# A change to a kernel

A Trainium2 kernel in raw Bass. Each change is traced through the code before it is run; then its result is given, and at the end why.

## The inputs

From the reference program:

~~~python
kernel_name = 'mk_gnn_preln_d1_gnn_r8_10062d'
_drawn_inputs = setup_inputs
def setup_inputs(seed: int=0):
    np.random.seed(seed)
    _w = jnp.asarray
    def _rec_inputs():
        import jax
        import jax.numpy as jnp
        _gk = jax.random.key(seed)
        x = -0.0003713 + 1 * jax.random.normal(jax.random.fold_in(_gk, 1), (6250, 256), jnp.float32)
        _s = jax.random.randint(jax.random.fold_in(_gk, 2), (50000,), 0, 6250, jnp.int32)
        _d = jax.random.randint(jax.random.fold_in(_gk, 3), (50000,), 0, 6250, jnp.int32)
        _loop = jnp.arange(6250, dtype=jnp.int32)
        src = jnp.concatenate([_s, _d, _loop])
        dst = jnp.concatenate([_d, _s, _loop])
        _o = jnp.argsort(dst, stable=True)
        src = src[_o]
        dst = dst[_o]
        edge_attr_96 = -4.21973e-05 + 0.999841 * jax.random.normal(jax.random.fold_in(_gk, 12), (106250, 96), jnp.float32)
        return (x, src, dst, edge_attr_96)
    x, src, dst, edge_attr_96 = _rec_inputs()
    def _L0_gnn_setup():
        import jax, jax.numpy as jnp
        import numpy as np
        N_NODES = 6250
        N_EDGES = 100000
        EDGE_F = 96
        NODE_F = 256
        GLOB_F = 64
        HIDDEN = 1024
        N_GRAPHS = 8
        MLP_IN = NODE_F + 3 * EDGE_F + GLOB_F
        key = jax.random.key(seed)
        ks = jax.random.split(key, 9)
        x = jax.random.normal(ks[0], (N_NODES, NODE_F), dtype=jnp.float32)
        edge_attr = jax.random.normal(ks[1], (N_EDGES, EDGE_F), dtype=jnp.float32)
        u = jax.random.normal(ks[2], (N_GRAPHS, GLOB_F), dtype=jnp.float32)
        W1 = jax.random.normal(ks[3], (MLP_IN, HIDDEN), dtype=jnp.float32) * (1.0 / np.sqrt(MLP_IN))
        b1 = jax.random.normal(ks[4], (HIDDEN,), dtype=jnp.float32) * 0.01
        W2 = jax.random.normal(ks[5], (HIDDEN, NODE_F), dtype=jnp.float32) * (1.0 / np.sqrt(HIDDEN))
        b2 = jax.random.normal(ks[6], (NODE_F,), dtype=jnp.float32) * 0.01
        edge_index = jax.random.randint(ks[7], (2, N_EDGES), 0, N_NODES, dtype=jnp.int64 if jax.config.jax_enable_x64 else jnp.int32)
        batch = jnp.sort(jax.random.randint(ks[8], (N_NODES,), 0, N_GRAPHS, dtype=jnp.int32))
        return {'x': x, 'edge_attr': edge_attr, 'u': u, 'W1': W1, 'b1': b1, 'W2': W2, 'b2': b2, 'edge_index': edge_index, 'batch': batch}
    _L0_gnn_all = _L0_gnn_setup()
    _L0_gnn_in = {k: v for k, v in _L0_gnn_all.items() if k in ('u', 'W1', 'b1', 'W2', 'b2')}
    del _L0_gnn_all
    return {'x': x, 'src': src, 'dst': dst, 'edge_attr_96': edge_attr_96, 'L0_gnn_u': _L0_gnn_in['u'], 'L0_gnn_W1': _L0_gnn_in['W1'], 'L0_gnn_b1': _L0_gnn_in['b1'], 'L0_gnn_W2': _L0_gnn_in['W2'], 'L0_gnn_b2': _L0_gnn_in['b2']}
def setup_inputs(seed=0):
    import zlib
    import numpy as np
    out = dict(_drawn_inputs(seed))
    spreads = {}
    factors = {'L0_gnn_b1': 8.0, 'L0_gnn_b2': 8.0}
    for name, (base, spread) in spreads.items():
        noise = np.random.default_rng([zlib.crc32(name.encode()), seed]).standard_normal(out[name].shape)
        drawn = base * np.exp(spread * noise) if base else spread * noise
        out[name] = jnp.asarray(drawn.astype(out[name].dtype))
    for name, factor in factors.items():
        out[name] = (out[name] * factor).astype(out[name].dtype)
    return out
~~~

## The kernel

This version passes the check below. Parts that the changes do not touch are left out, as marked.

~~~python
import itertools
import concourse.bass as bass
from concourse import mybir
P = 128
def gnn_block(nc, x, dst, edge, u, W1, b1, W2, b2, out):
    f32, f32r, i32, bf16 = mybir.dt.float32, mybir.dt.float32r, mybir.dt.int32, mybir.dt.bfloat16
    ALU, ACT, AX = mybir.AluOpType, mybir.ActivationFunctionType, mybir.AxisListType
    N, D = x.shape
    NE, F = edge.shape
    G = u.shape[1]
    H = W1.shape[1]
    HC = H // P
    K = D + 3 * F
    assert K + G == W1.shape[0]
    KC = K // P
    KR = K - KC * P
    CAT = KC * P + 3 * KR
    FMAX = 3.3895e38
    EPS = 1e-5
    PER = -(-N // P)
    TWICE = PER * P - N
    LOW = [2, 2, 5, 5, 8, 8, 9, 9, 10, 10, 10, 10, 10, 10, 11, 11, 12, 12, 12, 12, 13, 13, 13, 13, 14, 14, 14, 14, 15, 15, 15, 15,
           15, 15, 15, 15, 16, 16, 16, 16, 17, 17, 17, 17, 18, 18, 18, 18, 20]
    CAP = [15, 15, 15, 15, 16, 16, 17, 17, 17, 17, 17, 17, 18, 18, 19, 19, 19, 19, 19, 19, 20, 20, 20, 20, 21, 21, 21, 21, 22, 22,
           22, 22, 23, 23, 24, 24, 24, 24, 25, 25, 27, 27, 28, 28, 29, 31, 32, 35, 40]
    assert len(LOW) == len(CAP) == PER
    BATCHES = [[(4, 5)], [(6, 7)], [(8, 9), (44,)], [(10, 11), (45,)], [(12, 13), (46,)], [(14, 15), (47,)], [(16, 17), (48,)],
               [(18, 19), (42, 43)], [(20, 21), (40, 41)], [(22, 23), (38, 39)], [(24, 25), (36, 37)], [(26, 27), (34, 35)],
               [(28, 29), (32, 33)], [(0, 1), (2, 3)], [(30, 31)]]
    NB = len(BATCHES)
    NCH = NB * HC
    groups, tiles = [], []
    g_of, t_of = [], []
    for b, gs in enumerate(BATCHES):
# ... lines 35 to 37 left out
        for g in gs:
            lo, hi = LOW[g[0]], CAP[g[0]]
            assert all(LOW[i] == lo and CAP[i] == hi for i in g) and list(g) == list(range(g[0], g[0] + len(g)))
            groups.append((g[0], len(g), lo, hi - lo, k, len(tiles)))
            tiles.extend(g)
            k += len(g)
    assert sorted(tiles) == list(range(PER)) and len(tiles) == PER
    NG = len(groups)
    assert all(len(gs) <= 2 for gs in BATCHES)
    ELL, ES = 56, 26
    assert all(n * (k1 + k2) <= ELL and n * k2 <= ES for _, n, k1, k2, _, _ in groups)
    MASKED = 4
    assert all(k2 <= k1 or a < MASKED for a, _, k1, k2, _, _ in groups)
    KM = max(k2 for _, _, _, k2, _, _ in groups)
    XS = 4
    WARM = 26
    def width(b):
        return len(t_of[b])
    def before_in_slot(b, k):
        older = [c for c in range(b) if width(c) > k]
        return t_of[older[-1]][k] if older else None
    SC = 850
    SR = NE // SC
    STEP = 50
    SPR = SC // STEP
    NS = NE // STEP
    assert SR * SC == NE and SR <= P and SPR * STEP == SC and NS * STEP == NE
    WIN = 21 * STEP
    MEAN = NE // N
    def part(q):
        w = 160 if q <= 8 else 232 if q <= 24 else 304
        return max(0, MEAN * q + STEP // 2 - w // 2), w
    assert max(sum(part(q)) for q in range(PER + 1)) <= WIN
    ON_ACT = list(range(1, 45, 2))
    ON_DVE = [q for q in range(PER + 1) if q not in ON_ACT]
    ROW = 250
    NROW = NE // ROW
    assert NROW * ROW == NE
    def sbuf(name, shape, dt=f32):
        return nc.alloc_sbuf_tensor(name, shape, dt)
    w1h, w1l = sbuf("w1h", [P, KC, H], f32r), sbuf("w1l", [P, KC, H], f32r)
    w1r = sbuf("w1r", [3 * KR, H], f32r)
    w2h, w2l = sbuf("w2h", [P, HC, D], f32r), sbuf("w2l", [P, HC, D], f32r)
    b1e = sbuf("b1e", [P, HC])
    b2b = sbuf("b2b", [P, D])
    inh = [sbuf(f"inh{i}", [P, KC, 4 * P], f32r) for i in range(2)]
    inl = [sbuf(f"inl{i}", [P, KC, 4 * P], f32r) for i in range(2)]
    inr = [sbuf(f"inr{i}", [3 * KR, 4 * P], f32r) for i in range(2)]
    hff = sbuf("hff", [P, 2 * 4 * P])
    hf = [hff[:, i * 4 * P:(i + 1) * 4 * P] for i in range(2)]
# ... lines 88 to 91 left out
    SLOT = (ELL + ES) * F
# ... lines 93 to 95 left out
    mk = sbuf("mk", [P, PER, KM])
# ... lines 97 to 115 left out
    raw1r = hff[:, 0:H]
    raw2 = xrf[:, 2 * 4 * D:4 * 4 * D].rearrange("p (c d) -> p c d", d=D)
# ... lines 118 to 141 left out
    def psum(name, shape):
        return nc.alloc_psum_tensor(name, shape, f32)
# ... lines 144 to 146 left out
    S = nc.alloc_semaphore
    consts, seam_free = S("consts"), S("seam_free")
    sd_in, seam_in, dstp_in, w1a_in, w1b_in, w1r_in, w2_in, c_in, win_in = (S(n) for n in
        ("sd_in", "seam_in", "dstp_in", "w1a_in", "w1b_in", "w1r_in", "w2_in", "c_in", "win_in"))
    coarse, counted, row_ready = S("coarse"), S("counted"), S("row_ready")
    thr_ready, act_counts, dve_counts = S("thr_ready"), S("act_counts"), S("dve_counts")
    w_hi, w_lo, w_pool, bias_ps, bias_set = S("w_hi"), S("w_lo"), S("w_pool"), S("bias_ps"), S("bias_set")
    e_step, warm_up = S("e_step"), S("warm_up")
    idx_ready, mask_ready, bad_ready, bad_ps, bad_step, flag_ready = (S(n) for n in
        ("idx_ready", "mask_ready", "bad_ready", "bad_ps", "bad_step", "flag_ready"))
    dve_step, dve_turn, mb_step, t1_step = S("dve_step"), S("dve_turn"), S("mb_step"), S("t1_step")
# ... lines 158 to 160 left out
    masked, tree_done = S("masked"), S("tree_done")
# ... lines 162 to 168 left out
    dstp = nc.dram_tensor("dstp", [NS + WIN // STEP, STEP], i32, kind="Internal").ap()
    gsum = nc.dram_tensor("gsum", [N, F], f32, kind="Internal").ap()
    gmax = nc.dram_tensor("gmax", [N, F], f32, kind="Internal").ap()
    gcnt = nc.dram_tensor("gcnt", [N, 1], f32, kind="Internal").ap()
    dst_row = dst.rearrange("(r c) -> r c", c=ROW)
    dst_sd = dst.rearrange("(r c) -> r c", c=SC)
    XUSES = [[b for b in range(NB) if b % XS == i] for i in range(XS)]
    def xs_count(b):
        return 16 * sum(width(c) for c in range(b + 1) if c % XS == b % XS)
    def ell_count(g):
        return 32 * sum(groups[c][1] for c in range(g + 1) if c % 2 == g % 2)
    def evac_count(b, bank=1):
        return sum((width(c) + 1) // 2 for c in range(b)) + min(bank + 1, (width(b) + 1) // 2)
    def ybank(b, j):
        return yps[b % 2 * 2 + j // 2]
    def ks(j):
        return slice(j * P, (j + 1) * P)
    EARLY = 8
    assert max(BATCHES[0][0] + BATCHES[1][0]) < EARLY and min(BATCHES[0][0] + BATCHES[1][0]) >= MASKED
    assert width(0) == width(1) == 2 and len(groups) > 2 and g_of[1] == [1]
    def trans_at(b, k):
        return HC - 1 if b == 1 else (2, 3, 5, 6)[k]
    def trans_bank(b, k):
        return yps[2 + b] if b < 2 and k == 1 else tps
    with nc.Block() as block:
        @block.sync
        def _(sp):
# ... lines 196 to 203 left out
            for r in range(3):
                sp.dma_start(raw1r[r * KR:(r + 1) * KR, :], W1[KC * P:K, :]).then_inc(w1r_in, 16)
            sp.dma_start(raw2, W2.rearrange("(c p) d -> p c d", p=P)).then_inc(w2_in, 16)
            sp.dma_start(w1u, W1[K:K + G, :]).then_inc(c_in, 16)
            sp.dma_start(u0[:, :], u[0:1, :].rearrange("a g -> g a"), allow_slow_non_contiguous=True).then_inc(c_in, 16)
            sp.dma_start(b1c[:, :], b1.rearrange("(c p) -> p c", p=P), allow_slow_non_contiguous=True).then_inc(c_in, 16)
            sp.dma_start(b2b[:, :], b2.rearrange("(a d) -> a d", a=1).broadcast_to([P, D])).then_inc(c_in, 16)
            sp.wait_ge(flag_ready, 1)
            general = sp.value_load(flag[0:1, 0:1], min_val=0, max_val=1)
# ... lines 213 to 224 left out
        def _(pool):
# ... lines 226 to 250 left out
            pool.wait_ge(w1a_in, 16)
            pool.tensor_copy(w1h[:, 0:2, :], raw1[0]).then_inc(w_pool, 1)
            pool.wait_ge(w_pool, 1)
            pool.tensor_tensor(out=w1l[:, 0:2, :], in0=raw1[0], in1=w1h[:, 0:2, :], op=ALU.subtract).then_inc(w_pool, 1)
            def gather_x(b, ks_):
                if b >= XS and ks_[0] == 0:
                    pool.wait_ge(stored[b % XS], xs_count(b - XS))
                for k in ks_:
                    i = tiles[t_of[b][k]]
                    pool.indirect_dma_start(out=xr[:, b % XS, k, :], out_offset=None, in_=x,
                                            in_offset=bass.IndirectOffsetOnAxis(ap=nid[:, i:i + 1], axis=0)).then_inc(x_in[b % XS], 16)
            def gather_edges(g, idx, lo, kk):
                a, n, k1, k2, _, _ = groups[g]
                for j in range(n):
                    at = (j * (k1 + k2) + lo) * F
                    pool.indirect_dma_start(out=ell[g % 2][:, at:at + kk * F], out_offset=None, in_=edge,
                                            in_offset=bass.IndirectOffsetOnAxis(ap=idx[:, a + j:a + j + 1], axis=0)).then_inc(ell_in[g % 2], 16)
            def gather_group(g):
                _, _, k1, k2, _, _ = groups[g]
                if g >= 2:
                    pool.wait_ge(tree_done, g - 1)
                gather_edges(g, idx1, 0, k1)
                gather_edges(g, idx2, k1, k2)
            def scatter(b):
                for k, t in enumerate(t_of[b]):
                    i = tiles[t]
                    pool.wait_ge(evac_done, evac_count(b, k // 2))
                    pool.indirect_dma_start(out=out, out_offset=bass.IndirectOffsetOnAxis(ap=oidx[:, i:i + 1], axis=0),
                                            in_=xr[:, b % XS, k, :], in_offset=None,
                                            bounds_check=N - 1, oob_is_err=False).then_inc(stored[b % XS], 16)
            pool.wait_ge(idx_ready, 1)
            gather_x(0, [0])
            pool.wait_ge(idx_ready, 2)
            gather_edges(0, idx1, 0, groups[0][2])
            pool.wait_ge(idx_ready, 3)
            gather_edges(0, idx2, groups[0][2], groups[0][3])
            gather_x(0, list(range(1, width(0))))
            pool.wait_ge(flag_ready, 1)
            general = pool.value_load(flag[0:1, 0:1], min_val=0, max_val=1)
            def gather_general(g):
                a, n, _, _, _, _ = groups[g]
                with pool.If(general > 0):
                    pool.wait_ge(g_out, 48)
                    pool.wait_ge(gt_used, g)
                    for j in range(n):
                        for lo, size, rows in ((0, F, gsum), (F, F, gmax), (2 * F, 1, gcnt)):
                            pool.indirect_dma_start(out=gst[:, j, lo:lo + size], out_offset=None, in_=rows,
                                                    in_offset=bass.IndirectOffsetOnAxis(ap=nid[:, a + j:a + j + 1], axis=0)).then_inc(gt_in, 16)
            gather_general(0)
            pool.wait_ge(w_pool, 2)
            gather_group(1)
            for s in range(-1, NB + 1):
                if s + 2 < NB:
                    if s == 0:
                        pool.wait_ge(w_lo, 3)
                    gather_x(s + 2, list(range(width(s + 2))))
                for i, g in enumerate(g_of[s + 1] if s + 1 < NB else []):
                    if g + 1 < NG:
                        gather_general(g + 1)
                    if g == 0:
                        pool.wait_ge(idx_ready, 6)
                        pool.wait_ge(w_lo, 1)
                    if g + 2 < NG:
                        gather_group(g + 2)
                    if i == 0 and s >= 1:
                        scatter(s - 1)
                if s + 1 >= NB:
                    scatter(s - 1)
            for i in range(XS):
                pool.wait_ge(stored[i], xs_count(XUSES[i][-1]))
        @block.scalar
        def _(act):
            act.wait_ge(consts, 2)
            act.activation(warm[:, 0:1], pid[:, :], ACT.Sign)
            act.wait_ge(thr_ready, 1)
            act.wait_ge(win_in, 16)
            for i, q in enumerate(ON_ACT):
                lo, w = part(q)
                act.wait_ge(act_counts, max(i - 1, 0))
                act.activation(junka[i % 2][:, 0:w], dw[:, lo:lo + w], ACT.Sign, bias=thrh[:, q:q + 1], scale=-1.0,
                               accum_out=cnt[:, q:q + 1]).then_inc(act_counts, 1)
            act.wait_ge(w1b_in, 16)
            act.activation(w1h[:, 2:4, :], raw1[1], ACT.Copy).then_inc(w_hi, 1)
            act.wait_ge(w1r_in, 48)
            act.activation(w1r[:, :], raw1r[0:3 * KR, :], ACT.Copy).then_inc(w_hi, 1)
            act.wait_ge(w2_in, 16)
            act.activation(w2h[:, :, :], raw2, ACT.Copy).then_inc(w_hi, 1)
            act.activation(warm[:, 1:2], pid[:, :], ACT.Sqrt)
            def root(b):
                n = width(b)
                act.wait_ge(var_ready, b + 1)
                act.activation(sd_[:, b % 2, 0:n], ve[:, b % 2, 0:n], ACT.Sqrt).then_inc(std_ready, 1)
            def mask(g, piece=0, pieces=1):
                a, n, k1, k2, _, _ = groups[g]
                if g == 0:
                    act.wait_ge(mask_ready, 1)
                if g == 1 and piece == 0:
                    act.wait_ge(bias_ps, 1)
                if g == 2:
                    act.wait_ge(mask_ready, 2)
                if piece == 0:
                    act.wait_ge(ell_in[g % 2], ell_count(g))
                for at in range(n * k2 * piece // pieces, n * k2 * (piece + 1) // pieces):
                    j, e = at // k2, at % k2
                    src = (j * (k1 + k2) + k1 + e) * F
                    last = act.activation(es[g % 2][:, at * F:(at + 1) * F], ell[g % 2][:, src:src + F], ACT.Copy, scale=mk[:, a + j, e:e + 1])
                if piece == pieces - 1 or g == 0:
                    last.then_inc(masked, 1)
            def relu(C):
                cols = width(C // HC) * P
                m = C % HC
                act.wait_ge(l1_done, C + 1)
                act.wait_ge(lo_done, max(C - 1, 0))
                act.activation(hf[C % 2][:, 0:cols], l1ps[C % 2][:, 0:cols], ACT.Relu, bias=b1e[:, m:m + 1])
                act.wait_ge(l2_done, max(C - 2, 0))
                act.activation(hh[C % 3][:, 0:cols], l1ps[C % 2][:, 0:cols], ACT.Relu, bias=b1e[:, m:m + 1]).then_inc(hi_done, 1)
            def norm(b, k):
                old = before_in_slot(b, k)
                if k == 0:
                    act.wait_ge(ln_done, b + 1)
                    if b:
                        act.wait_ge(xb_done, b)
                if old is not None:
                    act.wait_ge(trans_done, old + 1)
                act.activation(cat[:, k, 0:D], xr[:, b % XS, k, :], ACT.Relu, bias=off[:, b % 2, k:k + 1], scale=rs[:, b % 2, k:k + 1]).then_inc(h_done, 1)
            def means(g):
                a, n, _, _, k, t = groups[g]
                act.wait_ge(tree_done, g + 1)
                for j in range(n):
                    c, sc = cat[:, k + j, :], rc[:, a + j:a + j + 1]
                    act.activation(c[:, D + 2 * F:KC * P], c[:, D:D + F - KR], ACT.Copy, scale=sc)
                    act.activation(c[:, KC * P:CAT].rearrange("p (r k) -> p r k", k=KR), c[:, None, D + F - KR:D + F].broadcast_to([P, 3, KR]),
                                   ACT.Copy, scale=sc).then_inc(outs_done, 1)
            def in_hi(b, k):
                act.wait_ge(trans_done, t_of[b][k] + 1)
                if k == 0 and b >= 2:
                    act.wait_ge(l1_done, (b - 1) * HC)
                act.activation(inh[b % 2][:, :, ks(k)], trans_bank(b, k)[:, :].rearrange("p (c n) -> p c n", n=P), ACT.Copy).then_inc(hiT_done, 1)
            def rem_in_hi(b):
                n = width(b)
                act.wait_ge(trans_done, t_of[b][-1] + 1)
                act.activation(inr[b % 2][:, 0:n * P], tpr[0:3 * KR, 0:n * P], ACT.Copy).then_inc(rem_hi, 1)
            def groups_in(b):
                return g_of[b] if b < NB else []
            def in_high(b, k):
                if b < NB and k < width(b):
                    in_hi(b, k)
                    if k == width(b) - 1:
                        rem_in_hi(b)
            mask(0, 0, 2)
            root(0)
            norm(0, 0)
            norm(0, 1)
            means(0)
            in_high(0, 0)
            in_high(0, 1)
            mask(1, 0, 2)
            act.wait_ge(bias_set, 1)
            relu(0)
            mask(1, 1, 2)
            relu(1)
            root(1)
# ... lines 413 to 417 left out
            relu(5)
            mask(2, 0, 2)
            means(1)
            relu(6)
            relu(7)
            in_high(1, 0)
            in_high(1, 1)
            mask(2, 1, 2)
            root(2)
            mask(3, 0, 2)
            for s in range(1, NB):
                b = s + 1
                n, gs, ahead = width(b) if b < NB else 0, groups_in(b), groups_in(b + 1)
                for m in range(HC):
                    if m == 1:
                        for k in range(min(n, 1)):
# ... lines 434 to 461 left out
        def _(pe):
# ... lines 463 to 473 left out
            def transposes(b, k):
# ... lines 475 to 478 left out
                pe.wait_ge(outs_done, t + 1)
                if t >= 2 or trans_bank(b, k) is tps and t:
                    pe.wait_ge(loT_done, t if trans_bank(b, k) is tps else t_of[b][0])
                for c in range(KC):
                    pe.transpose(trans_bank(b, k)[:, ks(c)], cat[:, k, ks(c)], ident[:, :])
                if k == 0 and b:
                    pe.wait_ge(rem_lo, b)
                pe.transpose(tpr[0:3 * KR, ks(k)], cat[:, k, KC * P:CAT], ident[:, :]).then_inc(trans_done, 1)
            def layer1(C):
                b, m = C // HC, C % HC
                cols = width(b) * P
                if m == 0:
                    pe.wait_ge(hiT_done, t_of[b][-1] + 1)
                if C >= 2:
                    pe.wait_ge(hi_done, C - 1)
                ps = l1ps[C % 2][:, 0:cols]
                for wt in (w1h, w1l):
                    if C == 0 and wt is w1l:
                        pe.wait_ge(w_pool, 2)
                    for c in range(KC):
                        if C == 0 and wt is w1l and c == 2:
                            pe.wait_ge(w_lo, 1)
                        pe.matmul(ps, wt[:, c, ks(m)], inh[b % 2][:, c, 0:cols], start=(c == 0 and wt is w1h), stop=False)
                if m == 0:
                    pe.wait_ge(loT_done, t_of[b][-1] + 1)
                for c in range(KC):
                    pe.matmul(ps, w1h[:, c, ks(m)], inl[b % 2][:, c, 0:cols], start=False, stop=False)
                if m == 0:
                    pe.wait_ge(rem_lo, b + 1)
                if C == 0:
                    pe.wait_ge(w_lo, 2)
                pe.matmul(ps, w1r[:, ks(m)], inr[b % 2][:, 0:cols], start=False, stop=True).then_inc(l1_done, 1)
            def layer2(C):
                b, m = C // HC, C % HC
                n = width(b)
                if m == 0:
                    if b >= 2:
                        pe.wait_ge(evac_done, evac_count(b - 2))
                pe.wait_ge(hi_done, C + 1)
                for j in range(n):
                    for wt in (w2h, w2l):
                        pe.matmul(ybank(b, j)[:, j % 2 * D:(j % 2 + 1) * D], hh[C % 3][:, ks(j)], wt[:, m, :],
                                  start=(m == 0 and j % 2 == 0 and wt is w2h), stop=False, skip_group_check=True)
                pe.wait_ge(lo_done, C + 1)
                for j in range(n):
                    last = pe.matmul(ybank(b, j)[:, j % 2 * D:(j % 2 + 1) * D], hl[C % 3][:, ks(j)], w2h[:, m, :],
                                     start=False, stop=(m == HC - 1), skip_group_check=True)
                last.then_inc(l2_done, 1)
            pe.wait_ge(w_pool, 1)
            pe.wait_ge(warm_up, 1)
            for _ in range(WARM):
                pe.matmul(yps[3][:, 0:2 * P], w1h[:, 0, 0:P], w1h[:, 1, 0:2 * P], start=True, stop=True)
            transposes(0, 0)
            transposes(0, 1)
            for C in range(NCH):
                s, m = C // HC, C % HC
                if C == 0:
                    pe.wait_ge(w_hi, 2)
                if C == 2:
                    pe.wait_ge(w_hi, 3)
                    pe.wait_ge(w_lo, 3)
                if C == HC:
                    layer2(C - 2)
                layer1(C)
                if C >= 2 and C != HC:
                    layer2(C - 2)
                for k in range(width(s + 1) if s + 1 < NB else 0):
                    if trans_at(s + 1, k) == m:
                        transposes(s + 1, k)
            for C in range(NCH - 2, NCH):
                layer2(C)
        @block.vector
        def _(dve):
            V = dve
# ... lines 553 to 555 left out
            dve.wait_ge(sd_in, 16)
            V.tensor_tensor(out=gcmp, in0=brow[:, None, :].broadcast_to([SR, SPR, P]),
                            in1=sd[0:SR, 0:SC].rearrange("p (r c) -> p r c", c=STEP)[:, :, 0:1].broadcast_to([SR, SPR, P]), op=ALU.is_gt).then_inc(coarse, 1)
            dve.wait_ge(consts, 2)
            V.tensor_scalar(out=lim[:, :], in0=pid[:, :], scalar1=float(P - 1), scalar2=float(TWICE), op0=ALU.is_equal, op1=ALU.mult).then_inc(dve_step, 1)
            dve.wait_ge(dve_step, next(step))
            V.tensor_scalar(out=thr[:, :], in0=thr[:, :], scalar1=lim[:, 0:1], scalar2=None, op0=ALU.subtract).then_inc(dve_step, 1)
            dve.wait_ge(dve_step, next(step))
            V.tensor_scalar(out=thrh[:, :], in0=thr[:, :], scalar1=-0.5, scalar2=None, op0=ALU.add).then_inc(thr_ready, 1)
# ... lines 565 to 572 left out
            V.tensor_scalar(out=lorow[:, :], in0=lorow[:, :], scalar1=0.0, scalar2=None, op0=ALU.max).then_inc(e_step, 1)
            V.tensor_tensor(out=t1[:, :], in0=lowrow[:, :], in1=caprow[:, :], op=ALU.subtract).then_inc(t1_step, 1)
            V.tensor_scalar(out=last1[:, :], in0=lowrow[:, :], scalar1=-1.0, scalar2=float(NE), op0=ALU.mult, op1=ALU.add)
            V.memset(badw[:, 1:4, :], 0.0)
            dve.wait_ge(t1_step, 1)
            dve.wait_ge(e_step, 1)
            V.scalar_tensor_tensor(out=lohalf[:, :], in0=wcrow[:, :], scalar=0.5, in1=lorow[:, :], op0=ALU.mult, op1=ALU.add).then_inc(e_step, 1)
            V.tensor_scalar(out=last2[:, :], in0=t1[:, :], scalar1=float(NE), scalar2=None, op0=ALU.add)
            dve.wait_ge(seam_in, 16)
# ... lines 582 to 595 left out
            dve.wait_ge(e_step, 3)
            V.scalar_tensor_tensor(out=eloc[:, odd], in0=cnt[:, odd], scalar=0.5, in1=lohalf[:, odd], op0=ALU.mult, op1=ALU.add).then_inc(dve_step, 1)
            dve.wait_ge(dve_step, next(step))
            V.tensor_tensor(out=dg[:, :], in0=eloc[:, 1:PER + 1], in1=eloc[:, 0:PER], op=ALU.subtract).then_inc(dve_step, 1)
            V.scalar_tensor_tensor(out=key[:, :], in0=eloc[:, 0:PER], scalar=64.0, in1=trow[:, :], op0=ALU.mult, op1=ALU.add)
            dve.wait_ge(dve_step, next(step))
            V.tensor_scalar(out=dg[:, :], in0=dg[:, :], scalar1=0.0, scalar2=127.0, op0=ALU.max, op1=ALU.min).then_inc(dve_step, 1)
            dve.wait_ge(dve_step, next(step))
            V.scalar_tensor_tensor(out=key[:, :], in0=dg[:, :], scalar=-2048.0 * 64.0, in1=key[:, :], op0=ALU.mult, op1=ALU.add).then_inc(dve_step, 1)
            V.tensor_scalar(out=basep[:, :], in0=thr[:, 0:1], scalar1=0.0, scalar2=None, op0=ALU.add)
            dve.wait_ge(dve_step, next(step))
            def order(r):
                V.max(out=top[:, r * 8:(r + 1) * 8], in_=key[:, :]).then_inc(dve_step, 1)
                dve.wait_ge(dve_step, next(step))
            def without(r):
                V.match_replace(out=key[:, :], in_to_replace=top[:, r * 8:(r + 1) * 8], in_values=key[:, :], imm_value=-1.0).then_inc(dve_step, 1)
                dve.wait_ge(dve_step, next(step))
            def indices(i):
# ... lines 614 to 620 left out
                V.tensor_scalar(out=ba[:, i], in0=bi_[:, i], scalar1=wstart[:, 0:1], scalar2=None, op0=ALU.add)
                V.tensor_scalar(out=dg[:, i], in0=di_[:, i], scalar1=-1.0, scalar2=127.0, op0=ALU.mult, op1=ALU.add).then_inc(dve_step, 1)
                dve.wait_ge(dve_step, next(step))
                V.tensor_tensor(out=ef[:, i], in0=ba[:, i], in1=dg[:, i], op=ALU.add).then_inc(dve_step, 1)
# ... lines 625 to 633 left out
            def overlap(i):
                w = i.stop - i.start
                return V.tensor_tensor(out=mk[:, i, :], in0=iotak[:, None, :].broadcast_to([P, w, KM]), in1=t1[:, i, None].broadcast_to([P, w, KM]), op=ALU.is_ge)
            early, late = slice(0, EARLY), slice(EARLY, PER)
            order(0)
            indices(early)
            V.tensor_tensor(out=t1[:, early], in0=t1[:, early], in1=s2[:, early], op=ALU.subtract).then_inc(dve_step, 1)
            dve.wait_ge(dve_step, next(step))
            overlap(slice(MASKED, EARLY)).then_inc(mask_ready, 1)
            for r in range(1, 7):
                without(r - 1)
                order(r)
            indices(late)
            V.tensor_tensor(out=t1[:, late], in0=t1[:, late], in1=s2[:, late], op=ALU.subtract).then_inc(dve_step, 1)
            V.tensor_tensor(out=ef[:, :], in0=ef[:, :], in1=s2[:, :], op=ALU.subtract)
            V.tensor_scalar(out=rc[:, :], in0=dg[:, :], scalar1=1.0, scalar2=None, op0=ALU.max)
# ... lines 650 to 658 left out
            overlap(slice(0, MASKED)).then_inc(mb_step, 1)
            V.tensor_tensor(out=mb[:, :, :], in0=iotak[:, None, :].broadcast_to([P, MASKED, KM]), in1=ef[:, 0:MASKED, None].broadcast_to([P, MASKED, KM]), op=ALU.is_lt).then_inc(mb_step, 1)
            dve.wait_ge(bad_ps, 1)
            V.tensor_copy(bad[0:1, :], yps[3][0:1, 0:2]).then_inc(dve_step, 1)
# ... lines 663 to 668 left out
            with dve.If(general > 0):
                dve.wait_ge(w_pool, 2)
                V.memset(eT[F:F + 1, :], 1.0).then_inc(g_upd, 1)
                for p, (rows_, first, op) in enumerate(((F + 1, 0.0, ALU.add), (F, -FMAX, ALU.max))):
# ... lines 673 to 679 left out
                            n = dve.value_load(gdst[0:1, bass.ds(j, 1)], min_val=0, max_val=N - 1)
                            V.drain()
                            V.tensor_tensor(out=nodeT[0:rows_, bass.ds(n, 1)], in0=nodeT[0:rows_, bass.ds(n, 1)], in1=eT[0:rows_, bass.ds(j, 1)], op=op)
                        V.drain()
                        V.sem_inc(g_used, 1)
                    V.sem_inc(g_done, 1)
                dve.wait_ge(g_out, 48)
            def slots(buf, n, per, lo, hi):
                return buf[:, 0:n * per * F].rearrange("p (n e) -> p n e", n=n)[:, :, lo * F:hi * F]
            def tree_head(g):
                a, n, k1, k2, _, _ = groups[g]
                e, s = ell[g % 2], es[g % 2]
                dve.wait_ge(masked, g + 1)
                if g == 0:
                    at = (k1 + k2 + k1) * F
                    dve.wait_ge(ell_in[0], ell_count(0))
                    V.tensor_tensor(out=s[:, k2 * F:2 * k2 * F].rearrange("p (e f) -> p e f", f=F), in0=e[:, at:at + k2 * F].rearrange("p (e f) -> p e f", f=F),
                                    in1=mk[:, a + 1, 0:k2, None].broadcast_to([P, k2, F]), op=ALU.mult).then_inc(dve_step, 1)
                    dve.wait_ge(dve_step, next(step))
                for lo in range(0, k1, k2):
                    w = min(k2, k1 - lo)
                    if lo:
                        dve.wait_ge(dve_step, next(step))
                    V.tensor_tensor(out=slots(s, n, k2, 0, w), in0=slots(s, n, k2, 0, w), in1=slots(e, n, k1 + k2, lo, lo + w), op=ALU.add).then_inc(dve_step, 1)
                dve.wait_ge(dve_step, next(step))
                if k2 > k1:
                    for j in range(n):
                        w2 = e[:, (j * (k1 + k2) + k1) * F:(j + 1) * (k1 + k2) * F].rearrange("p (e f) -> p e f", f=F)
                        V.tensor_tensor(out=w2, in0=w2, in1=mb[:, a + j, 0:k2, None].broadcast_to([P, k2, F]), op=ALU.min).then_inc(dve_step, 1)
                        dve.wait_ge(dve_step, next(step))
            def halve(out_, buf, n, per, size, op):
                h = size - size // 2
                return V.tensor_tensor(out=slots(buf, n, per, 0, size // 2) if out_ is None else out_, in0=slots(buf, n, per, 0, size // 2),
                                       in1=slots(buf, n, per, h, size), op=op)
            def tree_mid(g):
                a, n, k1, k2, _, _ = groups[g]
                halve(None, ell[g % 2], n, k1 + k2, k1 + k2, ALU.max)
                halve(None, es[g % 2], n, k2, k2, ALU.add).then_inc(dve_step, 1)
                dve.wait_ge(dve_step, next(step))
            def tree_tail(g):
                a, n, k1, k2, k, t = groups[g]
                b = next(c for c in range(NB) if g in g_of[c])
                mx, sm = k1 + k2 - (k1 + k2) // 2, k2 - k2 // 2
                old = [before_in_slot(b, k + j) for j in range(n)]
                while mx > 1 or sm > 1:
                    if mx == 2 or sm == 2:
                        for o in old:
                            if o is not None:
                                dve.wait_ge(trans_done, o + 1)
                    if sm > 1:
                        last = halve(cat[:, k:k + n, D:D + F] if sm == 2 else None, es[g % 2], n, k2, sm, ALU.add)
                        sm -= sm // 2
                    if mx > 1:
                        last = halve(cat[:, k:k + n, D + F:D + 2 * F] if mx == 2 else None, ell[g % 2], n, k1 + k2, mx, ALU.max)
                        mx -= mx // 2
                    if mx > 1 or sm > 1:
                        last.then_inc(dve_step, 1)
                        dve.wait_ge(dve_step, next(step))
                last.then_inc(tree_done, 1)
                with dve.If(general > 0):
                    dve.wait_ge(outs_done, t + n)
                    dve.wait_ge(gt_in, 48 * (t + n))
                    dve.wait_ge(tree_done, g + 1)
                    V.sem_inc(dve_turn, 1)
                    for j in range(n):
                        c, st = cat[:, k + j, :], gst[:, j, :]
                        V.tensor_copy(c[:, D:D + F], st[:, 0:F])
                        V.tensor_scalar(out=r2[:, 0, 0:1], in0=st[:, 2 * F:2 * F + 1], scalar1=1.0, scalar2=None, op0=ALU.min)
                        V.tensor_scalar(out=r2[:, 0, 1:2], in0=st[:, 2 * F:2 * F + 1], scalar1=1.0, scalar2=None, op0=ALU.max)
                        V.drain()
                        V.reciprocal(r2[:, 0, 2:3], r2[:, 0, 1:2])
                        V.drain()
                        V.tensor_scalar(out=c[:, D + F:D + 2 * F], in0=st[:, F:2 * F], scalar1=r2[:, 0, 0:1], scalar2=None, op0=ALU.mult)
                        V.tensor_scalar(out=c[:, D + 2 * F:KC * P], in0=st[:, 0:F - KR], scalar1=r2[:, 0, 2:3], scalar2=None, op0=ALU.mult)
                        V.tensor_scalar(out=c[:, KC * P:CAT].rearrange("p (r k) -> p r k", k=KR), in0=st[:, None, F - KR:F].broadcast_to([P, 3, KR]),
                                        scalar1=r2[:, 0, 2:3], scalar2=None, op0=ALU.mult)
                        V.drain()
                    V.sem_inc(gt_used, 1)
                V.sem_inc(over_done, 1)
            def moments(b):
                n = width(b)
                dve.wait_ge(x_in[b % XS], xs_count(b))
                for k in range(n):
                    last = V.bn_stats(out=stats[:, k, :], in_=xr[:, b % XS, k, :])
                last.then_inc(dve_step, 1)
                dve.wait_ge(dve_step, next(step))
                for k in range(n):
                    last = V.bn_aggr(out=mv[:, b % 2, k, :], in_=stats[:, k, :])
                last.then_inc(dve_step, 1)
                dve.wait_ge(dve_step, next(step))
                V.tensor_scalar(out=ve[:, b % 2, 0:n], in0=mv[:, b % 2, 0:n, 1], scalar1=EPS, scalar2=None, op0=ALU.add).then_inc(var_ready, 1)
            def scales(b):
                p, n = b % 2, width(b)
                dve.wait_ge(std_ready, b + 1)
                V.reciprocal(r0[:, p, 0:n], sd_[:, p, 0:n]).then_inc(dve_step, 1)
                dve.wait_ge(dve_step, next(step))
                V.tensor_tensor(out=r2[:, p, 0:n], in0=r0[:, p, 0:n], in1=r0[:, p, 0:n], op=ALU.mult).then_inc(dve_step, 1)
                dve.wait_ge(dve_step, next(step))
                V.tensor_tensor(out=r2[:, p, 0:n], in0=r2[:, p, 0:n], in1=ve[:, p, 0:n], op=ALU.mult).then_inc(dve_step, 1)
                dve.wait_ge(dve_step, next(step))
                V.tensor_scalar(out=r2[:, p, 0:n], in0=r2[:, p, 0:n], scalar1=-0.5, scalar2=1.5, op0=ALU.mult, op1=ALU.add).then_inc(dve_step, 1)
                dve.wait_ge(dve_step, next(step))
                V.tensor_tensor(out=rs[:, p, 0:n], in0=r0[:, p, 0:n], in1=r2[:, p, 0:n], op=ALU.mult).then_inc(dve_step, 1)
                dve.wait_ge(dve_step, next(step))
                V.scalar_tensor_tensor(out=off[:, p, 0:n], in0=mv[:, p, 0:n, 0], scalar=-1.0, in1=rs[:, p, 0:n], op0=ALU.mult, op1=ALU.mult).then_inc(ln_done, 1)
            def lo(C):
                cols = width(C // HC) * P
                dve.wait_ge(hi_done, C + 1)
                if C >= 3:
                    dve.wait_ge(l2_done, C - 2)
                V.tensor_tensor(out=hl[C % 3][:, 0:cols], in0=hf[C % 2][:, 0:cols], in1=hh[C % 3][:, 0:cols], op=ALU.subtract).then_inc(lo_done, 1)
            def in_lo(b, k):
                dve.wait_ge(hiT_done, t_of[b][k] + 1)
                V.tensor_tensor(out=inl[b % 2][:, :, ks(k)], in0=trans_bank(b, k)[:, :].rearrange("p (c n) -> p c n", n=P), in1=inh[b % 2][:, :, ks(k)], op=ALU.subtract).then_inc(loT_done, 1)
            def rem_in_lo(b):
                n = width(b)
                dve.wait_ge(rem_hi, b + 1)
                V.tensor_tensor(out=inr[b % 2][2 * KR:3 * KR, 0:n * P], in0=tpr[2 * KR:3 * KR, 0:n * P], in1=inr[b % 2][2 * KR:3 * KR, 0:n * P], op=ALU.subtract).then_inc(rem_lo, 1)
            def residual(b):
                n = width(b)
                dve.wait_ge(h_done, t_of[b][-1] + 1)
                for j in range(0, n, 2):
                    w = min(2, n - j)
                    last = V.tensor_tensor(out=xr[:, b % XS, j:j + w, :], in0=xr[:, b % XS, j:j + w, :], in1=cat[:, j:j + w, 0:D], op=ALU.add)
                last.then_inc(dve_step, 1)
                dve.wait_ge(dve_step, next(step))
                for j in range(0, n, 2):
                    w = min(2, n - j)
                    last = V.tensor_tensor(out=xr[:, b % XS, j:j + w, :], in0=xr[:, b % XS, j:j + w, :], in1=b2b[:, None, :].broadcast_to([P, w, D]), op=ALU.add)
                last.then_inc(xb_done, 1)
            def output(b):
                n = width(b)
                dve.wait_ge(l2_done, (b + 1) * HC)
                dve.wait_ge(xb_done, b + 1)
                for j in range(0, n, 2):
                    w = min(2, n - j)
                    V.tensor_tensor(out=xr[:, b % XS, j:j + w, :], in0=ybank(b, j)[:, 0:w * D].rearrange("p (j d) -> p j d", d=D),
                                    in1=xr[:, b % XS, j:j + w, :], op=ALU.add).then_inc(evac_done, 1)
            def in_low(b, k):
                if b < NB and k < width(b):
                    in_lo(b, k)
                    if k == width(b) - 1:
                        rem_in_lo(b)
            tree_head(0)
            V.sem_inc(warm_up, 1)
            moments(0)
            tree_mid(0)
            scales(0)
            tree_tail(0)
            dve.wait_ge(w_hi, 1)
            V.tensor_tensor(out=w1l[:, 2:4, :], in0=raw1[1], in1=w1h[:, 2:4, :], op=ALU.subtract).then_inc(w_lo, 1)
            in_low(0, 0)
            in_low(0, 1)
            dve.wait_ge(w_hi, 2)
            V.tensor_tensor(out=w1r[KR:2 * KR, :], in0=raw1r[KR:2 * KR, :], in1=w1r[KR:2 * KR, :], op=ALU.subtract).then_inc(w_lo, 1)
            dve.wait_ge(mb_step, 2)
            V.tensor_tensor(out=mk[:, 0:MASKED, :], in0=mk[:, 0:MASKED, :], in1=mb[:, :, :], op=ALU.mult).then_inc(mb_step, 1)
            dve.wait_ge(bias_ps, 1)
            V.tensor_tensor(out=b1e[:, :], in0=yps[0][:, 0:HC], in1=b1c[:, :], op=ALU.add).then_inc(bias_set, 1)
            dve.wait_ge(w_hi, 3)
            V.tensor_tensor(out=w2l[:, :, :], in0=raw2, in1=w2h[:, :, :], op=ALU.subtract).then_inc(w_lo, 1)
            overlap(late).then_inc(mask_ready, 1)
            moments(1)
            lo(0)
            tree_head(1)
            lo(1)
            tree_mid(1)
            lo(2)
            residual(0)
            scales(1)
            lo(3)
            tree_tail(1)
            lo(4)
            V.tensor_scalar(out=oidx[:, :], in0=ti_[:, :], scalar1=lim[:, 0:1], scalar2=8192.0, op0=ALU.is_lt, op1=ALU.mult).then_inc(dve_step, 1)
            dve.wait_ge(mb_step, 3)
            V.tensor_scalar(out=mb[:, :, :], in0=mk[:, 0:MASKED, :], scalar1=2.0, scalar2=-1.0, op0=ALU.mult, op1=ALU.add).then_inc(mb_step, 1)
            dve.wait_ge(dve_step, next(step))
            V.tensor_tensor(out=oidx[:, :], in0=oidx[:, :], in1=nid[:, :], op=ALU.add)
            dve.wait_ge(mb_step, 4)
            V.tensor_scalar(out=mb[:, :, :], in0=mb[:, :, :], scalar1=FMAX, scalar2=None, op0=ALU.mult)
            lo(5)
            lo(6)
            in_low(1, 0)
            in_low(1, 1)
            moments(2)
            residual(1)
            scales(2)
            tree_head(2)
            for s in range(1, NB + 1):
                b = s + 1
                n, gs = (width(b), g_of[b]) if b < NB else (0, [])
                for m in range(HC):
                    if s * HC + m - 1 < NCH:
                        lo(s * HC + m - 1)
                    if m == 0 and n:
                        tree_mid(gs[0])
                    if m == 1 and n:
                        tree_tail(gs[0])
                    if m == 2:
                        output(s - 1)
                        if len(gs) > 1:
                            tree_head(gs[1])
                    if m == 3:
                        in_low(b, 0)
                        if len(gs) > 1:
# ... lines 885 to 900 left out
_INS = ["x", "dst", "edge_attr_96", "L0_gnn_u", "L0_gnn_W1", "L0_gnn_b1", "L0_gnn_W2", "L0_gnn_b2"]
def kernel(**inputs):
# ... lines 903 to 908 left out
    for name in _INS:
        a = _np.ascontiguousarray(inputs[name])
        arrays[f"in_{name}"] = a
        args.append(nc.dram_tensor(f"in_{name}", a.shape, _mybir.dt.from_np(a.dtype), kind="ExternalInput").ap())
    shape = inputs["x"].shape
    args.append(nc.dram_tensor("out_y", shape, _mybir.dt.float32, kind="ExternalOutput").ap())
# ... lines 915 to 918 left out
~~~

## The check

Each version is built for the chip and then run in the instruction-level simulator with its race detector on. The run must end, and the outputs must be finite and agree with the reference within bounds. A version can fail by a data race, a semaphore race, a deadlock, NaN or inf, wrong values, a read of memory that it has not written, or a refusal by the build. The simulator fills memory that was never written with NaN and refuses most reads of bytes that still belong to an earlier tile.

## Change 1, to the kernel above

~~~diff
--- before.py
+++ after.py
@@ -50,7 +50,7 @@
     assert all(k2 <= k1 or a < MASKED for a, _, k1, k2, _, _ in groups)
     KM = max(k2 for _, _, _, k2, _, _ in groups)
     XS = 4
-    WARM = 26
+    WARM = 46
     def width(b):
         return len(t_of[b])
     def before_in_slot(b, k):
@@ -278,6 +278,9 @@
                     pool.indirect_dma_start(out=out, out_offset=bass.IndirectOffsetOnAxis(ap=oidx[:, i:i + 1], axis=0),
                                             in_=xr[:, b % XS, k, :], in_offset=None,
                                             bounds_check=N - 1, oob_is_err=False).then_inc(stored[b % XS], 16)
+            pool.wait_ge(w_hi, 1)
+            pool.wait_ge(w_pool, 2)
+            pool.tensor_tensor(out=w1r[KR:2 * KR, :], in0=raw1r[KR:2 * KR, :], in1=w1r[KR:2 * KR, :], op=ALU.subtract).then_inc(w_pool, 1)
             pool.wait_ge(idx_ready, 1)
             gather_x(0, [0])
             pool.wait_ge(idx_ready, 2)
@@ -285,6 +288,9 @@
             pool.wait_ge(idx_ready, 3)
             gather_edges(0, idx2, groups[0][2], groups[0][3])
             gather_x(0, list(range(1, width(0))))
+            pool.wait_ge(w_hi, 3)
+            pool.wait_ge(w_pool, 3)
+            pool.tensor_tensor(out=w2l[:, :, :], in0=raw2, in1=w2h[:, :, :], op=ALU.subtract).then_inc(w_pool, 1)
             pool.wait_ge(flag_ready, 1)
             general = pool.value_load(flag[0:1, 0:1], min_val=0, max_val=1)
             def gather_general(g):
@@ -302,7 +308,7 @@
             for s in range(-1, NB + 1):
                 if s + 2 < NB:
                     if s == 0:
-                        pool.wait_ge(w_lo, 3)
+                        pool.wait_ge(w_pool, 4)
                     gather_x(s + 2, list(range(width(s + 2))))
                 for i, g in enumerate(g_of[s + 1] if s + 1 < NB else []):
                     if g + 1 < NG:
@@ -329,10 +335,10 @@
                 act.wait_ge(act_counts, max(i - 1, 0))
                 act.activation(junka[i % 2][:, 0:w], dw[:, lo:lo + w], ACT.Sign, bias=thrh[:, q:q + 1], scale=-1.0,
                                accum_out=cnt[:, q:q + 1]).then_inc(act_counts, 1)
+            act.wait_ge(w1r_in, 48)
+            act.activation(w1r[:, :], raw1r[0:3 * KR, :], ACT.Copy).then_inc(w_hi, 1)
             act.wait_ge(w1b_in, 16)
             act.activation(w1h[:, 2:4, :], raw1[1], ACT.Copy).then_inc(w_hi, 1)
-            act.wait_ge(w1r_in, 48)
-            act.activation(w1r[:, :], raw1r[0:3 * KR, :], ACT.Copy).then_inc(w_hi, 1)
             act.wait_ge(w2_in, 16)
             act.activation(w2h[:, :, :], raw2, ACT.Copy).then_inc(w_hi, 1)
             act.activation(warm[:, 1:2], pid[:, :], ACT.Sqrt)
@@ -342,19 +348,17 @@
                 act.activation(sd_[:, b % 2, 0:n], ve[:, b % 2, 0:n], ACT.Sqrt).then_inc(std_ready, 1)
             def mask(g, piece=0, pieces=1):
                 a, n, k1, k2, _, _ = groups[g]
-                if g == 0:
-                    act.wait_ge(mask_ready, 1)
                 if g == 1 and piece == 0:
                     act.wait_ge(bias_ps, 1)
-                if g == 2:
-                    act.wait_ge(mask_ready, 2)
+                if g <= 2:
+                    act.wait_ge(mask_ready, g)
                 if piece == 0:
                     act.wait_ge(ell_in[g % 2], ell_count(g))
                 for at in range(n * k2 * piece // pieces, n * k2 * (piece + 1) // pieces):
                     j, e = at // k2, at % k2
                     src = (j * (k1 + k2) + k1 + e) * F
                     last = act.activation(es[g % 2][:, at * F:(at + 1) * F], ell[g % 2][:, src:src + F], ACT.Copy, scale=mk[:, a + j, e:e + 1])
-                if piece == pieces - 1 or g == 0:
+                if piece == pieces - 1:
                     last.then_inc(masked, 1)
             def relu(C):
                 cols = width(C // HC) * P
@@ -397,7 +401,6 @@
                     in_hi(b, k)
                     if k == width(b) - 1:
                         rem_in_hi(b)
-            mask(0, 0, 2)
             root(0)
             norm(0, 0)
             norm(0, 1)
@@ -506,7 +509,7 @@
                 if m == 0:
                     pe.wait_ge(rem_lo, b + 1)
                 if C == 0:
-                    pe.wait_ge(w_lo, 2)
+                    pe.wait_ge(w_pool, 3)
                 pe.matmul(ps, w1r[:, ks(m)], inr[b % 2][:, 0:cols], start=False, stop=True).then_inc(l1_done, 1)
             def layer2(C):
                 b, m = C // HC, C % HC
@@ -536,7 +539,7 @@
                     pe.wait_ge(w_hi, 2)
                 if C == 2:
                     pe.wait_ge(w_hi, 3)
-                    pe.wait_ge(w_lo, 3)
+                    pe.wait_ge(w_pool, 4)
                 if C == HC:
                     layer2(C - 2)
                 layer1(C)
@@ -689,13 +692,14 @@
             def tree_head(g):
                 a, n, k1, k2, _, _ = groups[g]
                 e, s = ell[g % 2], es[g % 2]
-                dve.wait_ge(masked, g + 1)
                 if g == 0:
-                    at = (k1 + k2 + k1) * F
                     dve.wait_ge(ell_in[0], ell_count(0))
-                    V.tensor_tensor(out=s[:, k2 * F:2 * k2 * F].rearrange("p (e f) -> p e f", f=F), in0=e[:, at:at + k2 * F].rearrange("p (e f) -> p e f", f=F),
-                                    in1=mk[:, a + 1, 0:k2, None].broadcast_to([P, k2, F]), op=ALU.mult).then_inc(dve_step, 1)
+                    V.tensor_tensor(out=s[:, 0:n * k2 * F].rearrange("p (n e f) -> p n e f", n=n, f=F),
+                                    in0=e[:, 0:n * (k1 + k2) * F].rearrange("p (n e f) -> p n e f", n=n, f=F)[:, :, k1:k1 + k2, :],
+                                    in1=mk[:, a:a + n, 0:k2, None].broadcast_to([P, n, k2, F]), op=ALU.mult).then_inc(dve_step, 1)
                     dve.wait_ge(dve_step, next(step))
+                else:
+                    dve.wait_ge(masked, g)
                 for lo in range(0, k1, k2):
                     w = min(k2, k1 - lo)
                     if lo:
@@ -826,18 +830,14 @@
             tree_mid(0)
             scales(0)
             tree_tail(0)
-            dve.wait_ge(w_hi, 1)
+            dve.wait_ge(w_hi, 2)
             V.tensor_tensor(out=w1l[:, 2:4, :], in0=raw1[1], in1=w1h[:, 2:4, :], op=ALU.subtract).then_inc(w_lo, 1)
             in_low(0, 0)
             in_low(0, 1)
-            dve.wait_ge(w_hi, 2)
-            V.tensor_tensor(out=w1r[KR:2 * KR, :], in0=raw1r[KR:2 * KR, :], in1=w1r[KR:2 * KR, :], op=ALU.subtract).then_inc(w_lo, 1)
             dve.wait_ge(mb_step, 2)
             V.tensor_tensor(out=mk[:, 0:MASKED, :], in0=mk[:, 0:MASKED, :], in1=mb[:, :, :], op=ALU.mult).then_inc(mb_step, 1)
             dve.wait_ge(bias_ps, 1)
             V.tensor_tensor(out=b1e[:, :], in0=yps[0][:, 0:HC], in1=b1c[:, :], op=ALU.add).then_inc(bias_set, 1)
-            dve.wait_ge(w_hi, 3)
-            V.tensor_tensor(out=w2l[:, :, :], in0=raw2, in1=w2h[:, :, :], op=ALU.subtract).then_inc(w_lo, 1)
             overlap(late).then_inc(mask_ready, 1)
             moments(1)
             lo(0)
@@ -859,17 +859,19 @@
             V.tensor_scalar(out=mb[:, :, :], in0=mb[:, :, :], scalar1=FMAX, scalar2=None, op0=ALU.mult)
             lo(5)
             lo(6)
+            lo(7)
             in_low(1, 0)
             in_low(1, 1)
             moments(2)
             residual(1)
+            lo(8)
             scales(2)
             tree_head(2)
             for s in range(1, NB + 1):
                 b = s + 1
                 n, gs = (width(b), g_of[b]) if b < NB else (0, [])
                 for m in range(HC):
-                    if s * HC + m - 1 < NCH:
+                    if HC < s * HC + m - 1 < NCH:
                         lo(s * HC + m - 1)
                     if m == 0 and n:
                         tree_mid(gs[0])
~~~

### Trace

**Step 1. The hunks in order.**
- `WARM` 26 → 46: more matmuls on `yps[3]`, operands `w1h[:, 0]` and `w1h[:, 1]`.
- Pool gains the `w1r[KR:2*KR]` subtraction (`w_pool` 3) and the `w2l` subtraction (`w_pool` 4).
- Pool's wait before `gather_x(2)`: `w_lo` 3 → `w_pool` 4.
- Scalar: `w1r` copied before `w1h[:, 2:4]`, so `w_hi` 1 and 2 swap meaning.
- `mask`: `mask_ready` waits for g <= 2 and `masked` increments change; the `mask(0, 0, 2)` call is removed.
- PE waits: `w_lo` 2 → `w_pool` 3, `w_lo` 3 → `w_pool` 4.
- `tree_head`: group 0 is masked wholly on Vector; the others wait for `masked` g.
- Vector: `w_hi` 1 → 2 before `w1l`; two subtractions and two waits removed.
- `lo(7)` and `lo(8)` move before the loop, and the loop guard becomes `HC < ...`.

**Step 2. Shapes.** K = 256 + 288 = 544, KC = 4, KR = 32, HC = 8. Group 0 is (4, 5): k1 = 8, k2 = 8, n = 2. Group 1 is (6, 7): k1 = 9, k2 = 8.

**Step 3. Warm matmuls.** Can 46 of them disturb another user of `yps[3]`? PE waits for `w_pool` 1 and `warm_up` 1. Vector issues `sem_inc(warm_up)` after `tree_head(0)`, which has waited for completions later than the `bad` copy out of `yps[3]`. The count adds no access of a new kind, and PE's own later uses of bank 3 follow in program order, in which matmuls complete. No conflict appears.

**Step 4. Who produces each `w_hi` and `w_pool` value.** `w_hi`: `w1r` = 1, `w1h[:, 2:4]` = 2, `w2h` = 3, all on Scalar. `w_pool`: `w1h[:, 0:2]` = 1, `w1l[:, 0:2]` = 2, `w1r` rows = 3, `w2l` = 4, all on Pool and chained by its own waits. Pool waits for `w_hi` 1 before reading `w1r` and `raw1r`; Scalar reached that after `w1r_in` 48. Pool waits for `w_hi` 3 before `w2l`, which carries `w2_in`. Vector's `w1l[:, 2:4]` now waits for `w_hi` 2, the right producer. PE at C = 0 waits for `w_hi` 2, covering both copies, `w_lo` 1 for `w1l[:, 2:4]`, and `w_pool` 3 before the `w1r` matmul. At C = 2 it has `w_hi` 3 and `w_pool` 4 before `layer2(0)`. Every weight read is covered.

**Step 5. Pool operands.** Are they legal? Both subtractions have all operands in SBUF, rows 32 to 63 or all 128, with f32r outputs as in `w1l[:, 0:2]`. The Trainium skill (GPSIMD Engine Reference) warns that one Pool instruction may read stale bytes written by another core in the preceding one. Here the inputs come from DMA and Scalar, so that hazard does not arise.

**Step 6. Storage under the raw weights.** `raw1r` is `hff[:, 0:H]`, which is also `hf[0]` and `hf[1]`. Could `relu(0)` overwrite it while Pool still reads? `relu(0)` waits for `l1_done` 1, and the incrementing matmul follows PE's `wait_ge(w_pool, 3)`. That orders it, and `relu(1)` comes later still. `raw2` is slots 2 and 3 of `xr`. The first write there is `gather_x(2)`, behind `w_pool` 4; slot 3 follows at s = 1. `gather_x(1)` at s = -1 touches slot 1 only. Declarations for `raw1` are left out, but its release waits (`w_pool` 2, `w_lo` 1) keep their meanings.

**Step 7. Does Pool's earlier blocking form a cycle?** Pool now stands on `w_hi` 1 before the first gather. Scalar issues that copy after the counts and `w1r_in`; the counts need `thr_ready` and `win_in`. Vector's first need for one of these gathers is `tree_head(0)`, after all its `idx_ready` increments. Pool then stands on `w_hi` 3, which needs only input DMAs that SP issues before its `flag_ready` wait. Lines 196 to 203 of SP are left out; no printed line closes a cycle.

**Step 8. Group 0 mask on Vector.** The output is 2·8·96 elements of `es[0]` as [P, 2, 8, 96]. `in0` takes slots 8 to 15 of each 16, equal to the old `src = (j*(k1+k2)+k1+e)*F`. `in1` is `mk[:, 4:6, 0:8]` broadcast over 96. Is three free dimensions too many? The skill's DVE scalar-operands page calls the form `s3s3d3_tt` (three 3-D patterns), and its SBUF page counts partitions separately through `num_active_channels`. Three free dimensions fit.

Who wrote `mk[:, 4:6]`? Vector's `overlap(slice(MASKED, EARLY))`. The skill's VectorE page says the drain alone does not make a same-engine read safe. Between them lie six `without`/`order` rounds, each waiting on a later instruction's `dve_step`, and Vector is strict FIFO, so the write has completed. `ell[0]` is covered by `ell_in[0]` at 64. The following add waits for `next(step)`.

**Step 9. Scalar without `mask(0)`.** Its lost waits were `mask_ready` 1 and `ell_in[0]`. `mask(1)` now waits for `mask_ready` 1 itself; `mask(2)` waits for 2. `masked` becomes 1 after `mask(1)` and 2 after `mask(2)`, matching `wait_ge(masked, g)` for g = 1, 2; a late g such as 30 waits for 30, the thirtieth increment. `means(0)` still has `tree_done` 1. `mask(2)` rewrites `es[0]` only after its gather, which waited for `tree_done` 1. In `tree_head(0)`, `moments(0)` and `tree_mid(0)` Vector no longer trails `w2h`, but these write no slot of `raw2`, and `raw1[1]` is still read afterwards by Vector itself.

**Step 10. `lo(7)` early.** It needs `hi_done` 8 and `l2_done` 5. `relu(7)` precedes `in_high(1, 0)` on Scalar and needs `l1_done` 8, `lo_done` 6 and `l2_done` 5. `layer1(7)` needs `hi_done` 6, and `layer2(4)` needs `lo_done` 5. None needs `in_low(1, ...)`, so it proceeds.

**Step 11. `lo(8)` before `scales(2)`.** It needs `hi_done` 9 and `l2_done` 6. `relu(8)` needs `l1_done` 9 and `lo_done` 7. PE at C = 8 runs `layer2(6)` with `lo_done` 7, then `layer1(8)` with `hiT_done` 4, `loT_done` 4 and `rem_lo` 2; the last two come from `in_low(1, ...)`, earlier on Vector. Scalar before its loop has `root(2)`, served by `moments(2)`, and `mask(3, 0, 2)`, served by `gather_group(3)` after `tree_done` 2.

Could Scalar need `scales(2)` before `relu(8)`? The first printed branch is `if m == 1`, after the whole m = 0 trip. Lines 434 to 461 are left out, and the place of `relu` in them is not guessed.

Buffers: `lo(8)` writes `hl[2]`, last read by `layer2(5)`, covered by `l2_done` 6. `relu(8)` rewrites `hf[0]` after `lo(6)`.

**Step 12. Loop guard.** At s = 1, m = 0 gives 7 and m = 1 gives 8, both skipped; m = 2 gives 9. At s = 2, m = 0 gives 15. At s = 15, m = 0 gives 119, the last; 120 fails `< NCH`. Each chunk is done once, in order.

**Step 13. Weighing.** No fault emerges. The riskiest new access is Pool's read of `raw1r` under `hf`, closed by `pe.wait_ge(w_pool, 3)` ahead of the `l1_done` increment; next is `lo(8)` ahead of `scales(2)`, whose remaining doubt is in unseen Scalar lines. The forecast is that the version passes.

Verdict before the run: it passes the check (chance of passing: 86 in 100).

### Result

The version failed with a data race.

~~~text
RaceCondition: Serialization hazard (Pool instruction with Q7 core 0 reading SBUF partitions 32-47 then Pool instruction with Q7 core 2 reading SBUF partitions 32-47): the earlier instruction is Pool instruction #59 and engine Pool is only synchronized with Pool instructions through #58 when the current instruction issues; two Q7 cores both reading, or both writing, the same 16 SBUF partitions at the same time can corrupt data and hang the Pool engine (seen on trn2 hardware). Make the Pool engine wait for the earlier instruction's completion before it issues the current one.
Earlier instruction:
I-191 :  PL TensorTensor wait:S[w_pool]>=2 out=[dt.float32r@w1r_set+32768:[[1024, 32], [1, 1024]]] in=[dt.float32@hff_set+32768:[[1024, 32], [1, 1024]], dt.float32r@w1r_set+32768:[[1024, 32], [1, 1024]]] op=AluOpType.subtract  update:S[w_pool]++1
Current instruction:
I-195 :  PL DMACopy out=[dt.float32@xr_set:[[4096, 128], [1, 256]]] in=[dt.float32@in_x_set:[[256, 6250], [1, 256]], dt.int32@nid_set+4:[[49, 128], [1, 1]], R[Pool_last_index_193]] queue=qPoolDynamic mode=Copy oob_is_err=True cce_op=AluOpType.bypass single_packet=False ant_dge_precooked=False  update:S[x_in0]+=16
~~~

## Trying a fix

The message pairs Pool instruction #59, I-191, with I-195. I-191 is the new subtraction on `w1r[KR:2 * KR]` and `raw1r[KR:2 * KR]`; with KR = 32 its operands start at partition 32, so Q7 core 0 reads partitions 32-47. I-195 is `gather_x(0, [0])`, whose index column `nid` spans 128 partitions from 0, so core 2 reads 32-47. Between them Pool waits only for `idx_ready` 1, which does not imply completion of I-191; its synchronization ends at #58, from `w_pool` 2. The added subtraction set this off. A repair must wait for `w_pool` 3 before the first gather. The later such wait, before `w2l`, stands after the early gathers. The `w2l` operands start at partition 0 and span 128, matching the gathers core for core, so that place needs nothing.

~~~diff
--- before.py
+++ after.py
@@ -282,4 +282,5 @@
             pool.wait_ge(w_pool, 2)
             pool.tensor_tensor(out=w1r[KR:2 * KR, :], in0=raw1r[KR:2 * KR, :], in1=w1r[KR:2 * KR, :], op=ALU.subtract).then_inc(w_pool, 1)
+            pool.wait_ge(w_pool, 3)
             pool.wait_ge(idx_ready, 1)
             gather_x(0, [0])
~~~

`w_pool` reaches 3 only when the subtraction completes, so no core still reads its shifted rows when a gather issues. The wait is on an instruction already issued, whose inputs are ready, so it adds no cycle and changes no count. The remaining risk is a second fault hidden by the first: the early `lo(8)` against Scalar lines left out, or storage shared in unseen declarations. The printed waits cover both as far as they show, which makes a pass likely. Chance of passing: 86 in 100.

The patched version passed the check.

The run confirms that `wait_ge(w_pool, 3)` ahead of the first gather removes the reported overlap and that the check finds no other fault; the patched version was not run on a chip. This cures the fault: Pool waits for the subtraction itself. The subtraction can no longer overlap the issue of `gather_x(0, [0])`. The later `w_pool` 3 wait before `w2l` is now redundant. No printed line shows another place to mend.

## Why change 1 failed

The deciding rule comes from the message: two Q7 cores may not read, or write, the same 16 partitions at once. The Trainium skill's GPSIMD page supports the other half, that consecutive Pool instructions are no barrier between cores. The hazard is real on trn2, so on a chip the failing version could corrupt data or hang the Pool engine (not run). Before the change this subtraction ran on Vector, and Pool's own `w1l[:, 0:2, :]` subtraction started at partition 0, with the gathers' core map.

The trace in hindsight. Step 5 went wrong. It held that "the inputs come from DMA and Scalar, so that hazard does not arise". That is true of the stale read it names, but it looked only backward, for data written by another core, and never asked which core serves partition 32 when the operand starts there, or what Pool issues next. Step 7 examined the same stretch of Pool only for a cycle. Step 4's "chained by its own waits" hid that the wait for 3 followed the early gathers. The printed slice `KR:2 * KR`, the full-height `nid[:, i:i + 1]` and the lone `idx_ready` wait between them were enough to show the overlap. Step 13 repeated the miss: it named Pool's read of `raw1r` under `hf` as the riskiest access, without weighing that instruction against the gather behind it.

Step 9 also cites "a late g such as 30". `BATCHES` holds 3 single-group and 12 two-group batches, so there are 27 groups and the last g is 26. Its `masked` count is 26, and the matching rule still holds.

To carry over. When work on a partition slice that does not start at 0 is moved to Pool, work out each core's partitions from the operand's start, and look at the Pool instructions before and after it, an indirect DMA's index read included. Where two of them both read, or both write, the same 16 partitions from different cores, Pool must wait for the earlier one's completion before it issues the later one.
